# A change to a kernel

A Trainium2 kernel in raw Bass. Each change is traced through the code before it is run; then its result is given, and at the end why.

## The inputs

From the reference program:

~~~python
kernel_name = 'mk_xattn_ffn_d4_seqx_r8_631e70'
~~~

The reference program's inputs, by name, type and shape:

~~~text
x: float32 [64, 64, 128]
ctx_1024: float32 [64, 64, 128]
mask_Bx1xSxS2_ff0: float32 [64, 1, 64, 64]
L0_xattn_wq: float32 [128, 128]
L0_xattn_bq: float32 [128]
L0_xattn_wk: float32 [128, 128]
L0_xattn_bk: float32 [128]
L0_xattn_wv: float32 [128, 128]
L0_xattn_bv: float32 [128]
L0_xattn_wo: float32 [128, 128]
L0_xattn_bo: float32 [128]
L0_xattn_time_decay: float32 []
L0_ffn_router_w: float32 [8, 128]
L0_ffn_w1: float32 [8, 128, 512]
L0_ffn_w2: float32 [8, 512, 128]
L1_ffn_gate_w: float32 [8, 128]
L1_ffn_gate_b: float32 [8]
L1_ffn_W1: float32 [8, 128, 512]
L1_ffn_b1: float32 [8, 512]
L1_ffn_W2: float32 [8, 512, 128]
L1_ffn_b2: float32 [8, 128]
L2_xattn_wq: float32 [128, 16, 8]
L2_xattn_wk: float32 [128, 16, 8]
L2_xattn_wv: float32 [128, 16, 8]
L2_xattn_wo: float32 [16, 8, 128]
L2_ffn_weight: float32 [128, 128]
L2_ffn_bias: float32 [128]
L3_xattn_W_qa: float32 [8, 128, 128]
L3_xattn_b_qa: float32 [8, 128]
L3_xattn_W_ka: float32 [8, 128, 128]
L3_xattn_b_ka: float32 [8, 128]
L3_xattn_W_va: float32 [8, 128, 128]
L3_xattn_b_va: float32 [8, 128]
L3_xattn_W_qt: float32 [8, 128, 128]
L3_xattn_b_qt: float32 [8, 128]
L3_xattn_W_kt: float32 [8, 128, 128]
L3_xattn_b_kt: float32 [8, 128]
L3_xattn_W_vt: float32 [8, 128, 128]
L3_xattn_b_vt: float32 [8, 128]
L3_xattn_W_o: float32 [8, 128, 128]
L3_xattn_b_o: float32 [8, 128]
L3_xattn_W_ffn: float32 [8, 128, 128]
L3_xattn_b_ffn: float32 [8, 128]
L3_xattn_gamma: float32 [8, 128]
L3_xattn_beta: float32 [8, 128]
L3_xattn_gating_factor: float32 [8]
L3_ffn_scale: float32 [128]
L3_ffn_centroids: float32 [8, 128]
L3_ffn_up_w: float32 [8, 128, 512]
L3_ffn_down_w: float32 [8, 256, 128]
~~~

## The kernel

This version passes the check below. Parts that the changes do not touch are left out, as marked.

~~~python
from contextlib import ExitStack
import concourse.bass as bass
from concourse import mybir
ALU = mybir.AluOpType
ACT = mybir.ActivationFunctionType
F32 = mybir.dt.float32
AX_X = mybir.AxisListType.X
NT = 32
NP = 16
SMALL = 2.0 ** -40
NBK = 8
NEG = -1000000000.0
MAGIC = 12582912.0
RW = 128
HALF = 14
PARTS = ((0, HALF), (HALF, NT))
SLOTS = [2 * (b - a) + 7 for a, b in PARTS]
NS = sum(SLOTS)
GROUPS = [(c, min(4, end - c)) for start, end in ((0, SLOTS[0]), (SLOTS[0], NS)) for c in range(start, end, 4)]
GA = -(-SLOTS[0] // 4)
NGF = len(GROUPS)
GROUP_OF = {c + j: g for g, (c, n) in enumerate(GROUPS) for j in range(n)}
PARTS1 = ((0, 16), (16, 24), (24, NT))
# ... lines 24 to 29 stand in the diff
SLOTS3 = [b - a + 7 for a, b in PARTS3]
NS3 = sum(SLOTS3)
GROUPS3 = [(c, min(4, end - c)) for start, end in ((0, SLOTS3[0]), (SLOTS3[0], NS3)) for c in range(start, end, 4)]
GA3 = -(-SLOTS3[0] // 4)
NG3 = len(GROUPS3)
NO3 = 8
GROUP3_OF = {c + j: g for g, (c, n) in enumerate(GROUPS3) for j in range(n)}
SQ = ["L0q", "L0k", "L0v", "L0o", "L2q", "L2k", "L2v", "L2o", "q0", "q0r", "q1", "q1r", "k0", "k0r", "k1", "k1r",
      "va", "vt", "o3", "ffn3"]
COL = ["bq0", "bk0", "q0", "q0r", "q1", "q1r", "k0", "k0r", "k1", "k1r", "gamma", "beta", "gf", "td", "bv0c"]
ROW = ["bv0", "bo0", "bv3", "bo3", "bffn3", "b2ffn", "scale3"]
SM = ["r0", "r1", "c3", "gb", "revi", "nh"]
CST = {"ident": 128, "ones": 128, "tri": 128, "cos": 128, "sin": 128, "dist": 64, "causal": 64, "km8": 4, "km16": 2, "jm": 4, "DS": 128, "DG": 1, "e1": 16, "chunk": 48, "places": 112}
SMALLS = ["dist", "causal", "km8", "km16", "jm", "DG", "e1"]
WIDES = ["ones", "tri", "cos", "sin", "DS", "chunk", "places"]
class Sig:
    def __init__(self, sem, by, counts):
        self.sem, self.by, self.up = sem, by, (sem, by)
        self.first, total = {}, 0
        for stage, n in counts.items():
            self.first[stage] = total
            total += n
    def at(self, stage, i):
        return self.by * (self.first[stage] + i + 1)
class Eng:
    def __init__(self, e, own):
        self.e, self.own, self.n, self.met, self.prev = e, own, 0, {}, None
    def wait_ge(self, sig, stage, i):
        if i >= 0 and self.met.get(sig.sem.name, 0) < sig.at(stage, i):
            self.met[sig.sem.name] = sig.at(stage, i)
            self.e.wait_ge(sig.sem, sig.at(stage, i))
    def after(self, n):
        if self.met.get(self.own.name, 0) < n:
            self.met[self.own.name] = n
            self.e.wait_ge(self.own, n)
    def tick(self, ins):
        ins.then_inc(self.own, 1)
        self.n += 1
        return self.n
    def alone(self):
        if self.prev and self.met.get(self.prev[0].name, 0) < self.prev[1]:
            self.met[self.prev[0].name] = self.prev[1]
            self.e.wait_ge(*self.prev)
    def raises(self, ins, sig, stage, i):
        ins.then_inc(*sig.up)
        self.prev = (sig.sem, sig.at(stage, i))
    def step(self, f, *a, **k):
        self.after(self.n)
        return self.tick(f(*a, **k))
def build(nc, x, ctx_in, mask, wsq, rows, consts, wq2, w1a, w2a, w1b, w2b, b1, b2, upw, dnw, out):
    with ExitStack() as es:
        def sb(name, shape, dt=F32):
            return es.enter_context(nc.sbuf_tensor(name, shape, dt))
        def psum(name, n):
            return es.enter_context(nc.psum_tensor(name, [128, n], F32))
        def sig(name, by=1, **counts):
            return Sig(es.enter_context(nc.semaphore(name)), by, counts)
        V, S, G, T = nc.vector, nc.scalar, nc.gpsimd, nc.tensor
# ... lines 88 to 107 left out
        big2 = sb("big2", [128, 4096])
# ... lines 109 to 152 left out
        xnb = [big2[:, 2048 + 256 * i:2304 + 256 * i] for i in range(6)]
        xxn = [big2[:, 3584 + 256 * i:3840 + 256 * i] for i in range(2)]
        xV = [Vall[:, 544 * i:544 * i + 544] for i in range(3)]
        qv = [uni[:, 8192 + 512 * i:8704 + 512 * i] for i in range(6)]
        su = [uni[:, 8192 + 128 * i:8320 + 128 * i] for i in range(9)]
        am = [sb(f"am{i}", [128, 64]) for i in range(2)]
        gt = sb("gt", [128, NT, 2])
        lgS = sb("lgS", [128, 8 * NT])
        xT1 = [sb(f"xT1_{i}", [128, 128]) for i in range(2)]
        fm = [sb(f"fm{i}", [128, 18]) for i in range(4)]
        rt = sb("rt", [128, 3400])
        rts = sb("rts", [128, 64])
        trash = sb("trash", [128, 64])
        gaps, gaps1 = sb("gaps", [128, NT]), sb("gaps1", [128, NT])
        etF = [sb(f"etF{i}", [128, 48], mybir.dt.int32) for i in range(2)]
        carry = sb("carry", [128, 16])
        nx = sb("nx", [128, NT])
        ids = sb("ids", [128, NT])
        tabI = sb("tabI", [128, 24], mybir.dt.uint32)
        still = sb("still", [128, 256])
        SP = {}
        SP["F0"] = (nc.dram_tensor("F0_xbuf", (128 * NS + 8192, RW), F32).ap(), nc.dram_tensor("F0_ybuf", (128 * NS + 128, 128), F32).ap())
        SP["F1"] = (nc.dram_tensor("F1_xbuf", (8192 + 16 * RANGE, RW), F32).ap(), nc.dram_tensor("F1_ybuf", (128 + 16 * RANGE, 128), F32).ap())
        rows_of_tokens = nc.dram_tensor("F1_rows", (128 * NT, 128), F32).ap()
        SP["F3"] = (nc.dram_tensor("F3_xbuf", (128 * NS3, RW3), F32).ap(),)
        idxT = sb("idxT", [128, NG3, 4], mybir.dt.uint32)
        idxS = sb("idxS", [128, NT, 2], mybir.dt.uint32)
        idxG = sb("idxG", [128, NT, 2], mybir.dt.uint32)
        mvb = [sb(f"mvb{i}", [128, 16]) for i in range(8)]
        gb = [gb2[:, 128 * i:128 * i + 128] for i in range(8)]
        b2r = sb("b2r", [128, 8, 128])
        b0, b1p, b2p = psum("b0", 512), psum("b1", 512), psum("b2", 512)
        bS = psum("bS", 1024)
        bP = psum("bP", 1024)
        b7 = psum("b7", 512)
        HB = [b2p[:, :], bS[:, 0:512], bS[:, 512:1024], b7[:, :]]
        YB = [bP[:, 0:512], bP[:, 512:1024]]
        ident, ones, tri = K["ident"], K["ones"], K["tri"]
        def centred(t):
            return bP[:, 0:128] if t % 2 and t >= NT - 6 else b7[:, 288:416]
        def w_(n):
            return W[:, SQ.index(n), :]
        def col(n):
            i = COL.index(n)
            return C[:, i:i + 1]
        def row(n):
            return R[:, ROW.index(n), :]
        def sm(n):
            return M[:, SM.index(n), :]
        xv = x.rearrange("b s d -> (b s) d").rearrange("(t p) d -> p t d", p=128)
        cv = ctx_in.rearrange("b s d -> (b s) d").rearrange("(t p) d -> p t d", p=128)
        ov = out.rearrange("b s d -> (b s) d").rearrange("(t p) d -> p t d", p=128)
        cvk = ctx_in.rearrange("b s d -> (b s) d").rearrange("(n k) d -> k n d", k=64)
        mv_ = mask.rearrange("b o q k -> (b o q) k").rearrange("(t p) k -> p t k", p=128)
        cin = big2[:, :].rearrange("p (t d) -> p t d", t=NT)
        W1 = big1[:, :].rearrange("p (e f) -> p e f", e=8)
        W2 = big2[:, :].rearrange("p (e c d) -> p e c d", e=8, c=4)
        W2n = big2[:, 0:2048].rearrange("p (e c d) -> p e c d", e=8, c=2)
        ld_id, ld_wq, ld_small = (sig(n, 16, su=1) for n in ("ld_id", "ld_wq", "ld_small"))
# ... lines 212 to 218 stand in the diff
        ld_v = [sig(f"ld_v{i}", 16, A1=8) for i in range(4)]
        zeroed = sig("zeroed", 16, su=5)
        scat = [sig(f"scat{h}", 16, F0=2 * (b - a), F1=(0, NT)[h], F3=PARTS3[h][1] - PARTS3[h][0]) for h, (a, b) in enumerate(PARTS)]
        fetched = [sig(f"fetched{i}", 16, F0=NGF // 4, F1=2, F3=NG3 // 4) for i in range(4)]
        stored = [sig(f"stored{i}", 16, F0=NGF // 2, F1=8) for i in range(2)]
        gathered = [sig(f"gathered{i}", 16, F0=8, F1=3 + EARLY // 8 + (8 if i % 4 >= 2 else (NT - EARLY) // 4),
                       F3=sum(n for _, n in GROUPS3[i::NO3])) for i in range(NO3)]
        sent = gathered
        f_c0 = sig("f_c0", F1=EARLY)
        s_eo, s_exp, s_zero = sig("s_eo", su=1), sig("s_exp", su=1), sig("s_zero", su=2)
        s_tr, s_cc, s_bv, s_bo = sig("s_tr", su=8), sig("s_cc", su=8), sig("s_bv", su=1), sig("s_bo", su=1)
        s_in, s_sums, s_wc = sig("s_in", su=1), sig("s_sums", su=1), sig("s_wc", su=1)
        tl = {L: NT for L in ("A0", "A1", "A2", "A3")}
        pr = {L: NP for L in ("A0", "A1", "A2", "A3")}
        b_vi = sig("b_vi", A0=3)
        b_cb = sig("b_cb", A1=NP, A2=NP)
        b_ve, b_rs = sig("b_ve", **pr), sig("b_rs", **pr)
        b_xn = sig("b_xn", A0=NP, A1=NP, A3=NP)
        b_T, b_Tc, b_On = (sig(n, **pr) for n in ("b_T", "b_Tc", "b_On"))
        b_V, b_nm = sig("b_V", A0=NP, A2=NP, A3=NP), sig("b_nm", A1=NP)
        b_Kx, b_Vc, b_xr = (sig(n, A0=NP, A1=NP, A2=NP) for n in ("b_Kx", "b_Vc", "b_xr"))
        b_QK, b_Qc = sig("b_QK", A0=NP, A2=NP), sig("b_Qc", A0=NP, A2=NP)
        b_OT, b_Oc, b_Y = (sig(n, A0=NP, A2=NP, A3=NP) for n in ("b_OT", "b_Oc", "b_Y"))
        b_xb = sig("b_xb", A0=NP)
        b_SC, b_Se, b_ex = (sig(n, **tl) for n in ("b_SC", "b_Se", "b_ex"))
        b_mx, b_sb = (sig(n, A0=NT, A1=NT, A2=NT) for n in ("b_mx", "b_sb"))
        b_Pa, b_Pb, b_Pc, b_Pd, b_AV = (sig(n, **tl) for n in ("b_Pa", "b_Pb", "b_Pc", "b_Pd", "b_AV"))
        c_vi = sig("c_vi", A3=3)
        c_xb, c_ks, c_qs, c_Vt, c_Vc, c_y, c_ve2, c_rs2, c_N, c_Nc, c_Z, c_xz = (
            sig(n, A3=NP) for n in ("c_xb", "c_ks", "c_qs", "c_Vt", "c_Vc", "c_y", "c_ve2", "c_rs2", "c_N", "c_Nc", "c_Z", "c_xz"))
        c_K, c_rk, c_Q, c_rq, c_Kx = (sig(n, A3=2 * NP) for n in ("c_K", "c_rk", "c_Q", "c_rq", "c_Kx"))
        m_ve, m_rs = (sig(n, F2=NBK) for n in ("m_ve", "m_rs"))
        f_xn, f_xT, f_xc = (sig(n, F2=NBK) for n in ("f_xn", "f_xT", "f_xc"))
        f_ls, f_le = sig("f_ls", F0=1, F1=1), sig("f_le", F0=1, F1=1)
        f_oh, f_rk = sig("f_oh", F0=2, F1=6, F3=2), sig("f_rk", F0=2, F1=4, F3=2)
        f_rc = sig("f_rc", F0=2, F1=3, F3=2)
        f_wc = sig("f_wc", F0=NS)
        t_ve, t_rs, t_nm, t_xn, t_lc = (sig(n, F0=NP, F1=NP, F3=NP) for n in ("t_ve", "t_rs", "t_nm", "t_xn", "t_lc"))
        t_xT, t_xc, t_lg = (sig(n, F0=NT, F1=NT, F3=NT) for n in ("t_xT", "t_xc", "t_lg"))
        f_is, f_gt = sig("f_is", F0=2, F1=3, F3=2), sig("f_gt", F0=2, F1=4)
        f_et, f_ec = sig("f_et", F0=NGF, F1=16, F3=NG3), sig("f_ec", F0=NGF, F1=16, F3=NG3)
        f_up = sig("f_up", F0=NS, F1=64, F3=NS3)
        f_hA, f_hV = sig("f_hA", F0=NS, F1=32, F3=NS3), sig("f_hV", F1=32, F3=NS3)
        f_dn, f_yo = sig("f_dn", F0=NS, F1=16, F3=NS3), sig("f_yo", F0=NGF, F1=16, F3=NG3)
        q_nm, q_z, q_ab, q_out, q_Y, q_xr = (sig(n, F2=NBK) for n in ("q_nm", "q_z", "q_ab", "q_out", "q_Y", "q_xr"))
        n_fx, n_xs, n_nx = (sig(n, F3=NP) for n in ("n_fx", "n_xs", "n_nx"))
        n_tab, n_ht, n_hcA, n_hcV = sig("n_tab", F0=2, F3=2), sig("n_ht", F3=NS3), sig("n_hcA", F3=NS3 // 2), sig("n_hcV", F3=NS3 - NS3 // 2)
        own = {n: es.enter_context(nc.semaphore(n + "_own")) for n in ("sp", "pool", "act", "dve", "pe")}
        KINDS = {"A0": 0, "A1": 1, "A2": 2, "A3": 3}
        NEXT = {"A0": "F0", "A1": "F1", "A2": "F2", "A3": "F3"}
        def sp_setup(q):
            q.e.dma_start(ident[:, :], consts["ident"]).then_inc(*ld_id.up)
            q.e.dma_start(wdT[:, :], wq2).then_inc(*ld_wq.up)
            q.e.dma_start(cin[:, 0:8, :], cv[:, 0:8, :]).then_inc(*ld_ctx[0].up)
            q.e.dma_start(k_small[:, :], consts["small"]).then_inc(*ld_small.up)
            q.e.dma_start(W[:, 0:4, :], wsq[:, 0:4, :]).then_inc(*ld_wa.up)
            q.e.dma_start(X[:, 0:8, :], xv[:, 0:8, :]).then_inc(*ld_x[0].up)
            q.e.dma_start(R[:, :, :], rows).then_inc(*ld_rows.up)
# ... lines 277 to 303 left out
            q.e.dma_start(ring,
                          SP[L][0][128 * c:128 * (c + n), :].rearrange("(c p) d -> p c d", p=128)).then_inc(*fetched[i % 4].up)
        def sp_store(q, L, i, c, n):
            o = uni[:, 9216 + 512 * (i % 2):][:, 0:128 * n]
            q.wait_ge(f_yo, L, i)
            q.e.dma_start(SP[L][1][128 * (c + 1):128 * (c + 1 + n), :].rearrange("(c p) d -> p c d", p=128),
                          o.rearrange("p (c d) -> p c d", c=n)).then_inc(*stored[i % 2].up)
        def sp_rows(q, L):
            for w in range(NP):
                q.wait_ge(t_xn, L, w)
                q.e.dma_start(rows_of_tokens[256 * w:256 * w + 256, :].rearrange("(i p) d -> p i d", p=128),
                              XA[:, 2 * w:2 * w + 2, :]).then_inc(*laid.up)
        def sp_sparse(q, L):
            def fetch(i):
                q.wait_ge(scat[1], L, NT - 1)
                q.wait_ge(f_et, L, i - 4)
                q.e.dma_start(ring1(i), SP[L][0][8192 + RANGE * i:8192 + RANGE * (i + 1), :].rearrange("(p c) d -> p c d", c=3)
                              ).then_inc(*fetched[i % 4].up)
            for i in range(16):
                if 8 <= i + 3 < 16:
                    fetch(i + 3)
                to = SP[L][1][128 + RANGE * i:128 + RANGE * (i + 1), :]
                q.wait_ge(f_yo, L, i)
                q.e.dma_start(to.rearrange("(c p) d -> p c d", c=3) if i < 8 else to.rearrange("(p c) d -> p c d", c=3),
                              rows1(i)).then_inc(*stored[i % 2].up)
        def sp_choices(q, L):
            def fetch(g):
                q.wait_ge(scat[int(g >= GA)], L, 2 * (PARTS[g >= GA][1] - PARTS[g >= GA][0]) - 1)
                sp_fetch(q, L, g, *GROUPS[g])
            for g in range(3):
                fetch(g)
            for g in range(NGF):
                if g + 3 < NGF:
                    fetch(g + 3)
                sp_store(q, L, g, *GROUPS[g])
        def sp_nearest(q, L):
            def fetch(g):
                h = int(g >= GA3)
                q.wait_ge(scat[h], L, PARTS3[h][1] - PARTS3[h][0] - 1)
                sp_fetch(q, L, g, *GROUPS3[g])
            q.wait_ge(b_AV, "A3", NT - 1)
            for g in range(NG3):
                fetch(g)
            for i in range(NO3):
                q.wait_ge(sent[i], L, sum(n for _, n in GROUPS3[i::NO3]) - 1)
        def sp_program(e):
            q = Eng(e, own["sp"])
            sp_setup(q)
            q.wait_ge(s_wc, "su", 0)
            q.wait_ge(s_cc, "su", 7)
            sp_weights(q, "F0", w1a, w2a, W2)
            for v in range(4):
                sp_values(q, v)
            sp_choices(q, "F0")
            sp_weights(q, "F1", w1b, w2b, W2)
            for v in range(4, NP):
                sp_values(q, v)
            q.e.dma_start(B1[:, :, :], b1).then_inc(*ld_bias.up)
# ... lines 362 to 368 stand in the diff
        EARLY1 = {29: (0, 3), 30: (3, 6), 31: (6, 9), 33: (9, 10), 35: (10, 12)}
        LATE1 = {2: (24, 26), 3: (26, 28), 4: (28, 29), 5: (29, 30), 6: (30, 31), 7: (31, 32)}
        AHEAD0 = {26: (0, 1), 27: (1, 3)}
        EARLY0 = {27: (3, 6), 28: (6, 9), 29: (9, 12), 30: (12, 15), 32: (15, 20), 34: (20, 23), 36: (23, 2 * HALF)}
        EARLY3 = {29: (0, 5), 30: (5, 8), 31: (8, 10), 32: (10, 12), 33: (12, 14), 34: (14, 15), 35: (15, HALF3)}
        SLOWER1 = {33: 3, 36: 3, 37: 5}
        TABLED1 = {34: (0, 1), 37: (1, 2), 40: (2, 10)}
        NORMED, SIZES = {16: 0, 18: 1, 27: 2, 30: 3, 35: 4}, {22: 0, 26: 1, 32: 2}
        LATER = {0: (2, 3), 1: (4, 5, 6, 7)}
        def values_of(v):
            return uni[:, 10240 + 512 * (v % 4):10752 + 512 * (v % 4)].rearrange("p (n d) -> p n d", n=4)
        def choices_of(F, t):
            return (1,) if F == "F1" and t < EARLY else (0, 1)
        def fetch_of(F, v, c):
            if F == "F0":
                return v // 2
            return 3 + EARLY // 8 + (v // 2 if c else (v - EARLY // 2) // 2)
        def ring1(i):
            return uni[0:PARTN, 9728 + 512 * (i % 4):10112 + 512 * (i % 4)].rearrange("p (c d) -> p c d", c=3)
        def rows1(i):
            return uni[0:PARTN, 7168 + 512 * (i % 2):7552 + 512 * (i % 2)].rearrange("p (c d) -> p c d", c=3)
        def ring_of(L, i, n):
            wide = RW3 if L == "F3" else RW
            return uni[:, 4 * wide * (i % 4):][:, 0:wide * n].rearrange("p (c d) -> p c d", c=n)
        def turned3(g):
            return uni[:, 4112 + 512 * (g % 2):4624 + 512 * (g % 2)]
        def hidden3(c):
            return (uni[:, base + 256 * (c % 3):base + 256 + 256 * (c % 3)] for base in (5136, 5904, 6672))
        def results3(g):
            n = GROUPS3[g][1]
            return uni[:, 7440 + 512 * (g % NO3):][:, 0:128 * n].rearrange("p (c d) -> p c d", c=n)
        def hT_of(c):
            return uni[:, 5120 + 512 * (c % 3):][:, 0:512], uni[:, 6656 + 512 * (c % 3):][:, 0:512]
        def steps_of(B):
            i, j = B % 3, B % 2
            return rt[:, 512 * i:512 * i + 512], uni[:, 8192 + 512 * j:8704 + 512 * j], uni[:, 9216 + 512 * i:9728 + 512 * i]
        def product_of(B):
            return b7[:, :] if B % 2 else bP[:, 512:1024]
        def turned_of(B):
            return rt[:, 2276 + 512 * (B % 2):2788 + 512 * (B % 2)]
        def xT_of(g):
            return uni[:, 8192 + 512 * (g % 2):][:, 0:512]
        def part_of(c):
            return int(c >= SLOTS[0])
        def ranks1_at(h):
            n = 16 * (PARTS1[h][1] - PARTS1[h][0])
            return b1p[:, 0:n], b1p[:, n:2 * n], n
        def place1(t):
            at = 8192 + PARTN * t if t < PARTS1[0][1] else PARTN * (t - PARTS1[0][1])
            return uni[:, at:at + PARTN]
        def places1(h):
            t0, t1 = PARTS1[h]
            at = 8192 if h == 0 else PARTN * (t0 - PARTS1[0][1])
            return uni[:, at:at + PARTN * (t1 - t0)].rearrange("p (t n) -> p t n", n=PARTN)
        def expert1(t):
            return rt[:, 2628 + 24 * t:2652 + 24 * t]
        def part3_of(c):
            return int(c >= SLOTS3[0])
# ... lines 427 to 468 left out
        def pe_choices(p, L):
# ... lines 470 to 483 left out
            def down(c):
# ... lines 485 to 488 left out
                for j in range(4):
                    ins = T.matmul(YB[g % 2][:, 128 * k_:128 * k_ + 128], hT_of(c)[0][:, 128 * j:128 * j + 128],
                                   big2[:, bass.ds(expert[c] * 512 + 128 * j, 128)], start=j == 0, stop=j == 3)
# ... lines 492 to 511 left out
        def pe_pairs(p, L, after):
            kind, F = KINDS[L], NEXT[L]
            after()
            def TR(v):
                src = X[:, 2 * v:2 * v + 2, :] if kind == 2 else pxn[v % 2].rearrange("p (i d) -> p i d", i=2)
                if kind == 2:
                    p.wait_ge(b_cb, L, v)
# ... lines 519 to 883 left out
        def pe_qlin(p, L, after):
            p.wait_ge(b_Pc, "A2", NT - 1)
            p.wait_ge(b_Pd, "A2", NT - 1)
            p.wait_ge(b_On, "A2", NP - 1)
# ... lines 888 to 903 left out
        def pe_nearest(p, L):
# ... lines 905 to 927 left out
            def down(c):
# ... lines 929 to 932 left out
                for k in range(2):
                    ins = T.matmul(YB[g % 2][:, 128 * k_:128 * k_ + 128], hT[c % 3][:, 128 * k:128 * k + 128],
                                   big2[:, bass.ds(expert[c] * 256 + 128 * k, 128)], start=k == 0, stop=k == 1)
# ... lines 936 to 962 left out
        def pe_program(e):
# ... lines 964 to 969 left out
            pe_pairs(p, "A2", lambda: p.wait_ge(f_yo, "F1", 15))
# ... lines 971 to 1300 left out
        def act_program(e):
# ... lines 1302 to 1307 left out
            act_pairs(a, "A2", lambda: a.wait_ge(f_yo, "F1", 15))
# ... lines 1309 to 1411 left out
        def dve_combine(d, F, v):
# ... lines 1413 to 1421 left out
            ins.then_inc(*b_cb.up)
        def dve_first(d, t):
            d.wait_ge(gathered[t % 8], "F1", 3 + t // 8)
            V.scalar_tensor_tensor(X[:, t, :], gb[t % 8], gt[:, t, 0:1], X[:, t, :], ALU.mult, ALU.add).then_inc(*f_c0.up)
# ... lines 1426 to 1541 left out
                if late == 0 and 0 <= v < HALF // 2:
                    dve_combine(d, L, v)
        def dve_pairs(d, L, pending=None, route=None, table=None):
            kind, F = KINDS[L], NEXT[L]
            done = {}
            def CB(v):
                dve_combine(d, pending, v)
            def ST(t):
                if pending:
                    d.wait_ge(b_cb, L, t // 2)
                else:
                    d.wait_ge(ld_x[t // 8], L, 0)
                done["st"] = d.tick(V.bn_stats(lst[t % 4][:, :], X[:, t, :]))
            def AG(t):
                v, i = t // 2, t % 2
                m = lnp[v % 4]
                d.after(done["st"])
                if kind == 1:
                    mq = lnq[v % 4]
                    n = d.tick(V.bn_aggr(mq[:, 3 * i:3 * i + 2], lst[t % 4][:, :]))
                    if i:
                        d.after(n)
                        V.tensor_reduce(mq[:, 6:8].unsqueeze(2), mq[:, 0:6].rearrange("p (i k) -> p i k", i=2)[:, :, 1:3], AX_X,
                                        ALU.add).then_inc(*b_ve.up)
                    return
                n = d.tick(V.bn_aggr(m[:, 2 * i:2 * i + 2], lst[t % 4][:, :]))
                if i == 0:
                    return
                d.after(n)
                if kind == 2:
                    V.tensor_scalar(m[:, 4:6], m[:, 1:4:2], 1e-5, 8.0, ALU.add, ALU.mult).then_inc(*b_ve.up)
                else:
                    d.tick(V.tensor_scalar(m[:, 6:8], m[:, 0:3:2], -1.0, None, ALU.mult))
                    V.tensor_scalar(m[:, 4:6], m[:, 1:4:2], 1e-5, None, ALU.add).then_inc(*b_ve.up)
            def KX(v):
                km = K["km8"][:, :].unsqueeze(2).to_broadcast([128, 4, 128])
                d.wait_ge(b_QK, L, v)
                d.wait_ge(b_SC, L, 2 * v - 3)
                for i in range(2):
                    kx = pKx[v % 2][:, 512 * i:512 * i + 512].rearrange("p (h k) -> p h k", h=4)
                    kin = b1p[:, 128 * i:128 * i + 128].unsqueeze(1).to_broadcast([128, 4, 128])
                    ins = V.scalar_tensor_tensor(kx, kin, col("bk0"), km, ALU.add, ALU.mult)
                ins.then_inc(*b_Kx.up)
            def SC(t):
                s_ = pS[t % 3]
                s3 = s_.rearrange("p (h k) -> p h k", h=16)
                p3 = bS[:, :].rearrange("p (h k) -> p h k", h=16)
                m_ = mx3[t % 3][:, :]
                if kind == 1:
                    d.wait_ge(b_Se, L, t)
                    n = d.tick(V.scalar_tensor_tensor(s_, s_, 0.0, s_, ALU.is_equal, ALU.subtract))
                    d.after(n)
                    d.wait_ge(b_sb, L, t - 3)
                    V.tensor_reduce(m_, s3, AX_X, ALU.min).then_inc(*b_mx.up)
                    return
                d.wait_ge(b_SC, L, t)
                d.wait_ge(b_Pb, L, t - 3)
                if kind == 0:
# ... lines 1600 to 1606 stand in the diff
                ins.then_inc(*b_Se.up)
                d.wait_ge(b_Se, L, t)
                d.wait_ge(b_sb, L, t - 3)
                V.tensor_reduce(m_, s3, AX_X, ALU.max).then_inc(*b_mx.up)
            def ON(w):
                av = b7[:, 0:288].rearrange("p (n d) -> p n d", d=9)
                den = rd2[w % 2][:, :].unsqueeze(2)
                d.wait_ge(b_AV, L, 2 * w + 1)
                n = d.tick(V.reciprocal(den, av[:, :, 8:9]))
                d.after(n)
                if kind == 1:
                    d.wait_ge(b_xr, L, w - 2)
                else:
                    d.wait_ge(b_OT, L, w - 2)
                V.tensor_tensor(pO[w % 2].rearrange("p (n d) -> p n d", d=8), av[:, :, 0:8], den.to_broadcast([128, 32, 8]),
                                ALU.mult).then_inc(*b_On.up)
            def NA(v):
                m = lnp[v % 4]
                d.wait_ge(b_rs, L, v)
                V.scalar_tensor_tensor(m[:, 10:12], lnq[v % 4][:, 0:4:3], -1.0, m[:, 8:10], ALU.mult, ALU.mult).then_inc(*b_nm.up)
            def LN(v):
                m = lnp[v % 4]
                d.wait_ge(b_nm, L, v)
                d.wait_ge(b_T, L, v - 2)
                for i in range(2):
                    ins = V.tensor_scalar(pxn[v % 2][:, 128 * i:128 * i + 128], X[:, 2 * v + i, :], m[:, 8 + i:9 + i],
                                          m[:, 10 + i:11 + i], ALU.mult, ALU.add)
                ins.then_inc(*b_xn.up)
            def XR(w):
                xp = X[:, 2 * w:2 * w + 2, :]
                d.wait_ge(b_Y, L, w)
                if kind == 0:
                    d.wait_ge(b_xb, L, w)
                V.tensor_tensor(xp, xp, b0[:, 0:256].rearrange("p (i d) -> p i d", i=2), ALU.add).then_inc(*b_xr.up)
            def MS(t):
                d.wait_ge(b_xr, L, t // 2)
                done["ms"] = d.tick(V.bn_stats(stb[t % 4][:, :], X[:, t, :]))
            def MA(t):
                mb = mvb[t // 4]
                d.after(done["ms"])
                n = d.tick(V.bn_aggr(mb[:, 2 * (t % 4):2 * (t % 4) + 2], stb[t % 4][:, :]))
                if t % 4 == 3:
                    d.after(n)
                    V.tensor_scalar(mb[:, 8:12], mb[:, 1:8:2], 1e-5, None, ALU.add).then_inc(*m_ve.up)
            def MV(w):
                mq = fmq[w % 4]
                d.wait_ge(b_xr, L, w)
                d.wait_ge(t_xn, F, w - 4)
                for i in range(2):
                    n = d.tick(V.bn_stats(stb[i][:, :], X[:, 2 * w + i, :]))
                d.after(n)
                for i in range(2):
                    n = d.tick(V.bn_aggr(mq[:, 3 * i:3 * i + 2], stb[i][:, :]))
                d.after(n)
                V.tensor_reduce(mq[:, 6:8].unsqueeze(2), mq[:, 0:6].rearrange("p (i k) -> p i k", i=2)[:, :, 1:3], AX_X,
                                ALU.add).then_inc(*t_ve.up)
            def NM(w):
                m = fm[w % 4]
# ... lines 1665 to 1968 left out
            yield False
            if last:
                d.wait_ge(f_rk, L, 3)
                V.tensor_copy(tabI[0:PARTN, :], bS[0:PARTN, 0:24]).then_inc(*f_gt.up)
                yield False
            if h == 0:
                yield go(V.tensor_copy, carry[:, :], sums[:, 112 + wd:128 + wd])
            elif not last:
                yield go(V.tensor_tensor, carry[:, :], carry[:, :], sums[:, 112 + wd:128 + wd], ALU.add)
            yield go(V.tensor_tensor, lg, lg, wide_(m1), ALU.subtract)
            if not last:
                yield go(V.tensor_tensor, gaps[:, t0:t1].unsqueeze(2), m2, m1, ALU.subtract)
            else:
                d.after(d.n)
                V.tensor_tensor(gaps[:, t0:t1].unsqueeze(2), m2, m1, ALU.subtract).then_inc(*f_ls.up)
                yield True
        def dve_table1(d, L, h):
            t0, t1 = PARTS1[h]
            nt = t1 - t0
            pos = rt[:, 1280:1280 + 2 * nt].rearrange("p (t c) -> p t c", c=2)[:, :, 0:1]
            slot, low = (rt[:, i:i + nt].unsqueeze(2) for i in (1360, 1376))
            at = rt[:, 2628 + 24 * t0:2628 + 24 * t1].rearrange("p (t k) -> p t k", k=24)
            go = d.step
            if h == 0:
                yield go(V.tensor_scalar, ids[:, :], K["chunk"][:, 0:NT], 128.0, K["DG"], ALU.mult, ALU.add)
            yield go(V.tensor_scalar, low, pos, 1.0 / PARTN, 0.5 / PARTN - 0.5 - 8192.0 / PARTN, ALU.mult, ALU.add)
            yield go(V.tensor_scalar, slot, low, MAGIC, MAGIC, ALU.add, ALU.subtract)
            yield go(V.scalar_tensor_tensor, low, slot, -float(PARTN), pos, ALU.mult, ALU.add)
            yield go(V.tensor_tensor, at, slot.to_broadcast([128, nt, 24]), K["chunk"][:, 0:24].unsqueeze(1).to_broadcast([128, nt, 24]), ALU.is_equal)
            yield go(V.tensor_tensor, at, at, ids[:, t0:t1].unsqueeze(2).to_broadcast([128, nt, 24]), ALU.mult)
            d.after(d.n)
            V.tensor_tensor(places1(h), low.to_broadcast([128, nt, PARTN]), K["places"][:, :].unsqueeze(1).to_broadcast([128, nt, PARTN]),
                            ALU.is_equal).then_inc(*f_oh.up)
            yield False
        def dve_sparse(d, L, route, table):
            def up(i):
                e = i % 8
                h = uni[:, 2048 * (i % 2):2048 * (i % 2) + 2048].rearrange("p (c n) -> p c n", c=4)
                d.wait_ge(f_dn, L, i - 2)
                d.wait_ge(ld_bias, L, 1)
                for j in (0, 2):
                    d.wait_ge(f_up, L, 4 * i + j)
                    V.tensor_scalar(h[:, j, 0:RANGE], HB[j][:, 0:RANGE], B1[:, e, j:j + 1], 0.0, ALU.add, ALU.max).then_inc(*f_hV.up)
            def down(i):
                y = YB[i % 2][0:PARTN, 0:384].rearrange("p (c d) -> p c d", c=3)
                d.wait_ge(f_dn, L, i)
                if i >= 2:
                    d.wait_ge(stored[i % 2], L, i // 2 - 1)
                V.tensor_tensor(rows1(i), y, b2r[0:PARTN, i % 8, :].unsqueeze(1).to_broadcast([PARTN, 3, 128]), ALU.add).then_inc(*f_yo.up)
            for step in route:
                if step is True:
                    advance(table, 1)
            d.wait_ge(f_le, L, 0)
            d.step(V.tensor_reduce, gaps1[:, :].unsqueeze(2), lgS[:, :].rearrange("p (t e) -> p t e", e=8), AX_X, ALU.add)
            d.step(V.reciprocal, gt[:, :, 0:1], gaps1[:, :].unsqueeze(2))
            d.step(V.tensor_tensor, gt[:, :, 1:2], gt[:, :, 0:1], gaps[:, :].unsqueeze(2), ALU.mult)
            up(0)
            for i in range(16):
# ... lines 2027 to 2034 stand in the diff
                return t.rearrange("p (n k) -> p n k", k=32)
            def over(t):
                return t.unsqueeze(2).to_broadcast([128, 16, 32])
            def offset(B):
                m = mvb[B]
                d.wait_ge(m_rs, L, B)
                V.scalar_tensor_tensor(m[:, 8:12], m[:, 0:8:2], -1.0, m[:, 12:16], ALU.mult, ALU.mult).then_inc(*q_nm.up)
                yield
            def scaled(B):
                z, m = steps_of(B)[0], am[B % 2]
                d.wait_ge(f_xn, L, B)
                n = d.tick(V.tensor_reduce(m[:, 0:16], blk(z), AX_X, ALU.max, apply_absolute_value=True))
                yield
                d.after(n)
                n = d.tick(V.tensor_scalar(m[:, 16:32], m[:, 0:16], 1.0 / 7.5, 1e-30, ALU.mult, ALU.max))
                yield
                d.after(n)
                n = d.tick(V.reciprocal(m[:, 32:48], m[:, 16:32]))
                yield
                d.after(n)
                V.tensor_tensor(blk(z), blk(z), over(m[:, 32:48]), ALU.mult).then_inc(*q_z.up)
                yield
            def rounded(B):
                z, a, g = steps_of(B)
                d.wait_ge(q_z, L, B)
                d.wait_ge(f_xT, L, B - 3)
                n = d.tick(V.tensor_scalar(g.bitcast(mybir.dt.int32), z.bitcast(mybir.dt.int32), 0x7F800000, None, ALU.bitwise_and))
                yield
                d.after(n)
                d.tick(V.tensor_scalar(g, g, 0.125, 0.125, ALU.mult, ALU.max))
                yield
                d.wait_ge(q_ab, L, B)
                n = d.tick(V.scalar_tensor_tensor(a, a, -(2.0 ** -24), z, ALU.mult, ALU.add))
                yield
                d.after(n)
                n = d.tick(V.scalar_tensor_tensor(z, g, MAGIC, a, ALU.mult, ALU.add))
                yield
                d.after(n)
                n = d.tick(V.scalar_tensor_tensor(a, g, -MAGIC, z, ALU.mult, ALU.add))
                yield
                d.after(n)
                V.tensor_tensor(blk(g), blk(a), over(am[B % 2][:, 16:32]), ALU.mult).then_inc(*q_out.up)
                yield
            def second(B):
                xb = X[:, 4 * B:4 * B + 4, :]
                d.wait_ge(q_Y, L, B)
                V.tensor_tensor(xb, xb, product_of(B).rearrange("p (t d) -> p t d", t=4), ALU.add).then_inc(*q_xr.up)
                yield
            yield from offset(0)
            yield from offset(1)
            yield from scaled(0)
            yield from scaled(1)
            yield from offset(2)
            for B in range(3):
                yield from rounded(B)
                yield from offset(B + 3)
                yield from scaled(B + 2)
            yield from rounded(3)
# ... lines 2093 to 2118 left out
            advance(route, 8)
            for i in range(NS3 + 4):
                if i < NS3:
                    d.wait_ge(f_hA, L, i)
                    d.wait_ge(n_ht, L, i - 3)
                    V.tensor_tensor(hm[i % 3], HN[i % 3][:, 0:256], gs[i % 3], ALU.mult).then_inc(*f_hV.up)
                if i >= 1:
                    advance(route, 8)
                c = i - 2
                if 0 <= c < NS3 and c % 2 == 0:
                    d.wait_ge(n_ht, L, c)
                    d.wait_ge(f_dn, L, c - 3)
                    V.tensor_copy(hT[c % 3], b1p[:, 0:256]).then_inc(*n_hcV.up)
                c = i - 4
                if 0 <= c < NS3 and c == sum(GROUPS3[GROUP3_OF[c]]) - 1:
                    g = GROUP3_OF[c]
                    n = GROUPS3[g][1]
                    ring = ring_of(L, g, n)
                    d.tick(V.tensor_copy(idxT[:, g, 0:n], ring[:, :, 256].bitcast(mybir.dt.uint32)))
                    d.wait_ge(f_dn, L, c)
                    if g >= NO3:
                        d.wait_ge(sent[g % NO3], L, GROUPS3[g - NO3][1] - 1)
                    d.after(d.n)
                    V.tensor_tensor(results3(g), YB[g % 2][:, 0:128 * n].rearrange("p (c d) -> p c d", c=n), ring[:, :, 128:256],
                                    ALU.add).then_inc(*f_yo.up)
        def dve_program(e):
            d = Eng(e, own["dve"])
            dve_setup(d)
            for step in dve_pairs(d, "A0", None, dve_route(d, "F0", 0)):
                pass
            third = [dve_route1(d, "F1", h) for h in range(2)]
            table = dve_table1(d, "F1", 1)
            second = dve_pairs(d, "A1", "F0", third, table)
            dve_choices(d, "F0", dve_route(d, "F0", 1), second)
            for step in second:
                pass
            for part in third:
                for step in part:
                    pass
            dve_sparse(d, "F1", dve_route1(d, "F1", 2), table)
            first = dve_route3(d, "F3", 0)
            after = dve_cross(d, "A3", first)
            blocks = dve_qlin(d, "F2", after)
            for step in dve_pairs(d, "A2", "F1", blocks):
                pass
            for step in blocks:
                pass
            for step in after:
                pass
            for step in first:
                pass
            dve_nearest(d, "F3", dve_route3(d, "F3", 1))
        def pool_moments(g, F, B):
            mb = mvb[B]
            g.wait_ge(m_ve, F, B)
            g.alone()
            g.raises(G.tensor_tensor(mb[:, 12:16], mb[:, 8:12], sm("nh")[:, 0:4], ALU.pow), m_rs, F, B)
        def pool_gather(g, L, stage, t):
# ... lines 2177 to 2186 stand in the diff
            kind, F = KINDS[L], NEXT[L]
            after()
            if kind == 0:
                for i in range(3):
                    v5 = pV[i].rearrange("p (n c h d) -> p n c h d", n=4, c=8, h=2)
                    g.alone()
                    g.step(G.memset, pV[i], 0.0)
                    g.step(G.memset, v5[0:64, :, :, 0, 8:9], 1.0)
                    g.after(g.n)
                    g.raises(G.memset(v5[64:128, :, :, 1, 8:9], 1.0), b_vi, L, i)
                g.wait_ge(ld_small, "su", 0)
            if pending == "F1":
                g.wait_ge(zeroed, "su", 4)
                for i in range(2):
                    g.wait_ge(stored[i], pending, 7)
            def RS(v):
                m = lnp[v % 4]
                g.wait_ge(b_ve, L, v)
                if kind == 1:
                    g.wait_ge(b_xn, L, v - 4)
                g.alone()
                g.raises(G.tensor_tensor(m[:, 8:10], lnq[v % 4][:, 6:8] if kind == 1 else m[:, 4:6], sm("nh")[:, 0:2], ALU.pow), b_rs, L, v)
            def LN(v):
                m = lnp[v % 4]
                g.wait_ge(b_T, L, v - 2)
                for i in range(2):
                    g.alone()
                    ins = G.tensor_scalar(pxn[v % 2][:, 128 * i:128 * i + 128], X[:, 2 * v + i, :], m[:, 6 + i:7 + i],
                                          m[:, 8 + i:9 + i], ALU.add, ALU.mult)
                    if i == 0:
                        g.prev = (g.own, g.tick(ins))
                    else:
                        g.raises(ins, b_xn, L, v)
            def XB(v):
                xp = X[:, 2 * v:2 * v + 2, :]
                g.wait_ge(s_in, "su", 0)
                g.alone()
                g.raises(G.tensor_tensor(xp, xp, row("bo0").unsqueeze(1).to_broadcast([128, 2, 128]), ALU.add), b_xb, L, v)
            def SB(t):
                s3 = pS[t % 3].rearrange("p (h k) -> p h k", h=16)
                g.wait_ge(b_mx, L, t)
                g.alone()
                g.raises(G.tensor_tensor(s3, s3, mx3[t % 3][:, :].unsqueeze(2).to_broadcast([128, 16, 64]), ALU.subtract), b_sb, L, t)
            def XR(w):
                xp = X[:, 2 * w:2 * w + 2, :]
                g.wait_ge(b_On, L, w)
                g.alone()
                g.raises(G.tensor_tensor(xp, xp, pO[w % 2].rearrange("p (i d) -> p i d", i=2), ALU.add), b_xr, L, w)
            def RM(w):
                m = fm[w % 4]
                g.wait_ge(t_ve, F, w)
                g.alone()
                g.raises(G.tensor_tensor(m[:, 6:8], fmq[w % 4][:, 6:8], sm("nh")[:, 0:2], ALU.pow), t_rs, F, w)
            for s in range(-9, NT + 7):
                if pending == "F0" and s + 9 == HALF:
                    for i in range(2):
                        g.wait_ge(stored[i], pending, NGF // 2 - 1)
                if pending and tile(s + 9) and not (pending == "F0" and s + 9 < HALF):
# ... lines 2245 to 2269 left out
        def pool_cross(g, L):
            g.wait_ge(b_AV, "A2", NT - 1)
# ... lines 2272 to 2364 left out
        def pool_sparse(g, L):
# ... lines 2366 to 2380 left out
            for t in range(EARLY):
                g.wait_ge(f_c0, L, t - 8)
# ... lines 2383 to 2395 left out
        def pool_program(e):
# ... lines 2397 to 2401 left out
            pool_pairs(g, "A2", lambda: g.wait_ge(f_yo, "F1", 15), "F1")
# ... lines 2403 to 2490 left out
~~~

## The check

Each version is built for the chip and then run in the instruction-level simulator with its race detector on. The run must end, and the outputs must be finite and agree with the reference within bounds. A version can fail by a data race, a semaphore race, a deadlock, NaN or inf, wrong values, a read of memory that it has not written, or a refusal by the build. The simulator fills memory that was never written with NaN and refuses most reads of bytes that still belong to an earlier tile.

## Change 1, to the kernel above

~~~diff
--- before.py
+++ after.py
@@ -24,6 +24,7 @@
 EARLY = 24
 PARTN = 112
 RANGE = 3 * PARTN
+FIRST = 4
 HALF3 = 16
 RW3 = 257
 PARTS3 = ((0, HALF3), (HALF3, NT))
@@ -212,7 +213,7 @@
         ld_ctx = [sig(f"ld_ctx{q}", 16, su=1) for q in range(4)]
         ld_wa, ld_rows, ld_rest = sig("ld_wa", 16, su=1), sig("ld_rows", 16, su=1), sig("ld_rest", 16, su=2)
         ld_x = [sig(f"ld_x{q}", 16, A0=1) for q in range(4)]
-        ld_mask = sig("ld_mask", 16, A2=1)
+        ld_mask = [sig(f"ld_mask{i}", 16, A2=1) for i in range(2)]
         ld_bias = sig("ld_bias", 16, F1=2)
         laid = sig("laid", 16, F1=NP)
         ld_w = [sig(f"ld_w{e}", 16, F0=2, F1=2, F3=2) for e in range(8)]
@@ -362,7 +363,10 @@
             q.e.dma_start(b2r[:, :, :], b2.unsqueeze(0).to_broadcast([128, 8, 128])).then_inc(*ld_bias.up)
             sp_rows(q, "F1")
             sp_sparse(q, "F1")
-            q.e.dma_start(big2[:, 0:2048].rearrange("p (t k) -> p t k", t=NT), mv_).then_inc(*ld_mask.up)
+            masks = big2[:, 0:2048].rearrange("p (t k) -> p t k", t=NT)
+            q.e.dma_start(masks[:, 0:FIRST, :], mv_[:, 0:FIRST, :]).then_inc(*ld_mask[0].up)
+            q.wait_ge(b_cb, "A2", 1)
+            q.e.dma_start(masks[:, FIRST:NT, :], mv_[:, FIRST:NT, :]).then_inc(*ld_mask[1].up)
             q.wait_ge(m_rs, "F2", NBK - 1)
             sp_weights(q, "F3", upw, dnw, W2n)
             sp_nearest(q, "F3")
@@ -1600,7 +1604,7 @@
                     ins = V.scalar_tensor_tensor(s3, p3, 8 ** -0.5, dec[:, :].unsqueeze(1).to_broadcast([128, 16, 64]),
                                                  ALU.mult, ALU.add)
                 else:
-                    d.wait_ge(ld_mask, L, 0)
+                    d.wait_ge(ld_mask[t >= FIRST], L, 0)
                     d.wait_ge(b_rs, L, t // 2)
                     mk = big2[:, 64 * t:64 * t + 64].unsqueeze(1).to_broadcast([128, 16, 64])
                     ins = V.scalar_tensor_tensor(s3, p3, lnp[t // 2 % 4][:, 8 + t % 2:9 + t % 2], mk, ALU.mult, ALU.add)
@@ -2027,8 +2031,8 @@
                 if i + 1 < 16:
                     up(i + 1)
                 down(i)
-                if i >= 10:
-                    for t in range((i - 10) * EARLY // 6, (i - 9) * EARLY // 6):
+                if 9 <= i < 15:
+                    for t in range((i - 9) * EARLY // 6, (i - 8) * EARLY // 6):
                         dve_first(d, t)
         def dve_qlin(d, L, after):
             def blk(t):
@@ -2177,10 +2181,10 @@
             v, i = t // 2, t % 2
             rows_ = SP[L][1][0:128 * (SLOTS[0] + 1), :] if L == "F0" and t < HALF else SP[L][1]
             g.wait_ge(b_cb, stage, v - 2)
-            if L == "F1":
-                g.wait_ge(f_c0, L, EARLY - 1)
             for c in choices_of(L, t):
                 n = 4 * (v % 2) + 2 * c + i
+                if L == "F1":
+                    g.wait_ge(f_c0, L, EARLY - 8 + n)
                 G.indirect_dma_start(gb[n], None, rows_,
                                      bass.IndirectOffsetOnAxis(ap=idxG[:, t, c:c + 1], axis=0)).then_inc(*gathered[n].up)
         def pool_pairs(g, L, after, pending=None):
~~~

### Trace

1. The diff, hunk by hunk.
 - `FIRST = 4`: a new constant, used in the mask load and in `SC`.
 - `ld_mask` becomes two semaphores, each 16 × one A2 event.
 - SP: the single mask DMA into `big2[:, 0:2048]` becomes tiles 0..3 (columns 0..255), a wait on `b_cb` A2 index 1, then tiles 4..31 (columns 256..2047).
 - `SC`, kind 2: the wait picks `ld_mask[t >= FIRST]`.
 - `dve_sparse`: the `dve_first` calls move from i = 10..15 to i = 9..14. They touch `gathered`, `gb`, `gt`, `X` and `f_c0`.
 - `pool_gather`: one wait on `f_c0` index 23 becomes a wait per choice on index `EARLY - 8 + n`. It guards `gb[n]`.

2. Names and counts. `t >= FIRST` is a Python bool indexing a list of two, so t = 0..3 give 0 and t = 4..31 give 1. Each semaphore gets one DMA with `.then_inc(*ld_mask[k].up)`, that is +16, and `at("A2", 0)` is 16·(0+0+1) = 16. `Eng.met` is keyed by semaphore name, and `ld_mask0` and `ld_mask1` differ, so neither wait is swallowed by the other. The printed declarations sum to about 150 semaphores against the 256 on the core in the Trainium skill's overview, of which some are reserved, so one more likely fits.

3. Mask bytes. `SC` reads `big2[:, 64*t:64*t+64]`. For t = 3 that is 192..255, inside the first DMA (4·64 = 256 columns). For t = 4 it is 256..319, the start of the second. For t = 31 it is 1984..2047, its end. No tile straddles the cut. Source and destination slices both have shape [128, n, 64].

4. Do the mask DMAs overwrite second-layer weights still in use? They follow `sp_sparse`, whose last trip holds `q.wait_ge(f_yo, L, 15)`. `f_yo` 15 comes from `down(15)` on DVE after `d.wait_ge(f_dn, L, 15)`, the last of the in-order matmuls. The first DMA sits where the old one did and the second only later. Among printed views, `xnb` and `xxn` start at column 2048 or above. Closed for what is printed.

5. Does the next writer of `big2` overtake the second mask DMA? `sp_weights(q, "F3", ...)` follows `q.wait_ge(m_rs, "F2", NBK - 1)`. Pool raises `m_rs` after `m_ve`; DVE raises the last `m_ve` in `MA(31)`, behind `b_xr` and hence behind the attention of the last pair. DVE had by then waited for `ld_mask[1]` at t = 4 and read all of its tiles. The order is carried DMA → DVE → Pool → SP.

6. Can SP's new wait close a cycle? `b_cb` A2 index 1 has value 16 + 2 = 18, posted by `dve_combine(d, "F1", 1)`. DVE first needs `ld_mask[1]` in `SC(4)`. For kind 2, `SC(4)` also has `d.wait_ge(b_rs, L, 2)`, which needs `b_ve` 2, the statistics of tiles 4 and 5, and these wait for `b_cb` 2. So combine 1 must precede `SC(4)` under any legal order of the left-out loop. Combine 1 itself needs `gathered` from Pool, which needs `stored[i]` index 7, DMAs that SP issued in `sp_sparse` before its wait. Nothing between SP's wait and `m_rs` is wanted by combine 0 or 1: the first mask part is already issued. No cycle.

7. The `dve_first` trips. i = 9: t from 0 to 3; i = 10: 4 to 7; i = 12: 12 to 15; i = 14: 20 to 23; i = 15: none. All 24 are covered once, in ascending order, so `f_c0` counts 1..24 as declared by `F1=EARLY`.

8. Can DVE hang at i = 9 where it did not at i = 10? `dve_first(0)` waits `gathered[0]` F1 index 3. Pool's gathers read first-choice rows, and the precise wait before that loop is left out. On the printed side, `up(10)` and `down(9)` have been issued before the call, so DVE has supplied `f_yo` 0..9. SP's stores 0..9 need `fetch(10)`, `fetch(11)` and `fetch(12)`, which need `f_et` 6, 7 and 8 and `scat`. PE and ACT work for those does not need `f_yo` 10. A Pool wait on the stores of ranges 0..7 therefore resolves, even one extended to 8 and 9. Only a hidden wait on range 10 would hang, and nothing printed suggests that. Within the loop Pool waits `f_c0` t − 8, so t = 8 needs `dve_first(0)`, which needs only gather 0. The ring of eight advances.

9. Is `gt` ready in `dve_first`? The skill page on the Vector engine warns that a same-engine read after write needs a semaphore. `gt[:, :, 0:1]` is written by `d.step(V.reciprocal, ...)`, and the following `d.step` does `self.after(self.n)`, waiting for that count. The move to i = 9 stays behind both. `X[:, t, :]` had its A1 updates and statistics finished before routing, well before i = 9.

10. The narrower `f_c0` wait. Does gathering into `gb[n]` overwrite data DVE has yet to read? The early user of `gb[n]` is each t with t % 8 = n; the last below 24 is 16 + n. The wait index is `EARLY - 8 + n` = 16 + n, exactly that `dve_first`. n = 0 gives 16, n = 7 gives 23, so every index is within 24. Later reuse is under `g.wait_ge(b_cb, stage, v - 2)`, unchanged.

11. Can two DMAs be in flight on one `gathered[n]`? The last early gather on n has index 3 + 2 = 5; `dve_first(16 + n)` waits for it before raising `f_c0` 16 + n. The next increment on n is index 6, issued after that, so `fetch_of` (6 + ...) counts the right DMA.

12. Did the old wait on 23 also order `X` between `dve_first` and the combine on DVE? Tile 0 has c = 1, n = 2: Pool waits `f_c0` 18, which covers `dve_first(0)`. Tile 1: n = 3, index 19. Tiles 2 and 3: n = 6 and 7, indices 22 and 23. After tile 3 Pool has met 23, so tiles 4..23 are covered. The combine's `gathered` wait thus carries the order for its own tiles. Besides, `pool_pairs` starts after `f_yo` 15, now issued after all 24 `dve_first`, so the full order holds through that path too, including the `idxG` reads.

13. Weighing. The riskiest access is the main gather into `gb[n]` under a shorter wait; index 16 + n names exactly its last reader. The split mask load is closed by matching tile bounds and by `b_rs` ordering combine 1 before `SC(4)`. The residue is Pool's hidden waits before the early gathers. The forecast is a pass.

Verdict before the run: it passes the check (chance of passing: 90 in 100).

### Result

The version passed the check. It also gave the right result on a Trainium2 chip.

## Why change 1 passed

A near version failed with a semaphore race:

~~~text
SemaphoreRace: DVE (I-9497) waits for semaphore $114 ld_mask >= 16, which can be met by SP (I-312) (incremented it to 16) and also by SP (I-314) (incremented it to 32): on hardware the wait may pass after either.
~~~

From that version to this one:

~~~diff
--- before.py
+++ after.py
@@ -214,5 +214,5 @@
         ld_wa, ld_rows, ld_rest = sig("ld_wa", 16, su=1), sig("ld_rows", 16, su=1), sig("ld_rest", 16, su=2)
         ld_x = [sig(f"ld_x{q}", 16, A0=1) for q in range(4)]
-        ld_mask = sig("ld_mask", 16, A2=2)
+        ld_mask = [sig(f"ld_mask{i}", 16, A2=1) for i in range(2)]
         ld_bias = sig("ld_bias", 16, F1=2)
         laid = sig("laid", 16, F1=NP)
@@ -365,7 +365,7 @@
             sp_sparse(q, "F1")
             masks = big2[:, 0:2048].rearrange("p (t k) -> p t k", t=NT)
-            q.e.dma_start(masks[:, 0:FIRST, :], mv_[:, 0:FIRST, :]).then_inc(*ld_mask.up)
+            q.e.dma_start(masks[:, 0:FIRST, :], mv_[:, 0:FIRST, :]).then_inc(*ld_mask[0].up)
             q.wait_ge(b_cb, "A2", 1)
-            q.e.dma_start(masks[:, FIRST:NT, :], mv_[:, FIRST:NT, :]).then_inc(*ld_mask.up)
+            q.e.dma_start(masks[:, FIRST:NT, :], mv_[:, FIRST:NT, :]).then_inc(*ld_mask[1].up)
             q.wait_ge(m_rs, "F2", NBK - 1)
             sp_weights(q, "F3", upw, dnw, W2n)
@@ -1605,5 +1605,5 @@
                                                  ALU.mult, ALU.add)
                 else:
-                    d.wait_ge(ld_mask, L, int(t >= FIRST))
+                    d.wait_ge(ld_mask[t >= FIRST], L, 0)
                     d.wait_ge(b_rs, L, t // 2)
                     mk = big2[:, 64 * t:64 * t + 64].unsqueeze(1).to_broadcast([128, 16, 64])
~~~

The easiest place to break was the mask load, now two DMAs with separate readers. With one `ld_mask`, the first DMA brings it to 16 and the second to 32. SP's only wait between them, `q.wait_ge(b_cb, "A2", 1)`, does not wait for the first mask DMA: `b_cb` is raised by `dve_combine`; the loop that places combine 1 against `SC(0)` is left out, but the reported race shows that combine 1 does not follow a wait for the mask. Both transfers can therefore be in flight together.

The message names that case: DVE I-9497 waits for `ld_mask >= 16`, which SP I-312 or SP I-314 may meet. The deciding rule is in the message, and the Trainium skill's page on DMA gives the reason: up to 16 engines finish independently, so two DMAs sharing a semaphore can fill a count before the first has landed. It asks for one semaphore per transfer in flight.

Here `ld_mask = [sig(f"ld_mask{i}", 16, A2=1) for i in range(2)]` gives each DMA its own, and `d.wait_ge(ld_mask[t >= FIRST], L, 0)` waits for its 16. The kernel before the change had a single mask DMA on the single semaphore.

The bounds agree: tiles 0..3 read columns 0..255, tiles 4..31 read 256..2047. The shorter Pool wait holds too: `EARLY - 8 + n` is 16 + n, the last early reader of `gb[n]`.

The trace in hindsight. The forecast was right. Step 2 decided it: one DMA per semaphore, each waited for at 16. It stated this as a count and a `met` key, without saying that a shared semaphore would race, and step 13 ranked the `gb[n]` gather as riskier. Recounted: `b_cb` A2 index 1 is 18; `dve_first` runs 4 × 6 = 24 tiles; gather index 5 is the last early one on each `gathered[n]`. Step 8 rested partly on left-out lines: Pool's waits before the early gathers, and PE and ACT not needing `f_yo` 10. The pass settles that doubt for the simulator, and the separate chip run also gave the right result.

To carry over. When one DMA is split into parts with separate waits, check whether anything orders the first part's completion before the second is issued; if not, each part needs its own semaphore.
